# Gated local and latent attention block with ternary feed-forward network

A Trainium2 kernel in raw Bass, and a series of changes to it. Each change is traced through the code, then its result is given.

The kernel takes sixteen sequences of 512 tokens through banded local attention and attention over latents, mixes the two by a gate, and adds an output projection, a normalisation and a ternary feed-forward network with Gelu. TensorE interleaves the second half of sequence i with the projections of sequence i + 2, in the order of `SECOND_HALF`, and buffers such as `Qs`, `Ks`, `rem` and `Vp` have one copy per parity. Before the scores of a sequence, the Vector engine reduces row maxima, splits them into two parts in `nmax_pair`, and SP moves them into two rows of `Qs` by `move_max`. Ordering between engines is by explicit semaphores, most with counts that grow over the sequences; `f_vec` and `p_vec` chain dependent Vector instructions.

## The inputs

The reference program's inputs, by name, type and shape:

~~~text
L0_attn_x: float32 [16, 512, 256]
L0_attn_qkv_w: float32 [256, 768]
L0_attn_qkv_b: float32 [768]
L0_attn_rq_w: float32 [256, 64]
L0_attn_rq_b: float32 [64]
L0_attn_rkv_w: float32 [256, 128]
L0_attn_rkv_b: float32 [128]
L0_attn_rout_w: float32 [64, 256]
L0_attn_rout_b: float32 [256]
L0_attn_out_w: float32 [256, 256]
L0_attn_out_b: float32 [256]
L0_attn_gl_w: float32 [16, 1]
L0_attn_gr_w: float32 [16, 1]
L0_ffn_w_up: float32 [1024, 256]
L0_ffn_w_down: float32 [256, 1024]
~~~

## The kernel

This version passes the check below. Parts that the changes do not touch are left out, as marked.

~~~python
from contextlib import ExitStack
import numpy as np
import concourse.bass as bass
from concourse import mybir
ALU = mybir.AluOpType
ACT = mybir.ActivationFunctionType
F32 = mybir.dt.float32
BF16 = mybir.dt.bfloat16
F16 = mybir.dt.float16
X = mybir.AxisListType.X
RADD = bass.bass_isa.ReduceOp.add
P = 128
NEG = -1.0e30
EPS = 1e-5
B, S, D = 16, 512, 256
H, HD = 16, 16
LH, LHD, LAT = 4, 16, 64
LD = LH * LHD
F = 1024
NB = S // P
KT = D // P
FT = F // P
CHUNK = S // LAT
SCALE = float(HD) ** -0.5
LSCALE = float(LHD) ** -0.5
VW = HD + 2
VN = HD + 1
RW = D + H
PVW = 32
QPART = (0, 0, 0, 1, 1, 2)
KPART = (0, 1, 2, 0, 1, 0)
ROWS = HD * len(QPART)
STACKED = 16 * 2 * len(QPART)
EXC, PAD = ROWS, ROWS + 1
MAXR = ROWS + 2
KA, KB = ROWS + 2, ROWS + 4
GT = 32
NG = P // GT
BAND = GT + P
HG = H // 4
NU = HG * NB
NPT = 3
MH = 3
NM = -(-NB * H // MH)
A_STEPS = 16
A_OF = [[v for v in range(NM) if v * A_STEPS // NM == u] for u in range(A_STEPS + 2)]
G32 = S // GT
HALF = S // 2
NR = 3
TRAIL = 2
NP_VEC, NF_VEC = 5, 19
QK, LAT_RQ, LAT_RKV, LAT_SCORES, LAT_EXP, VALUES = 0, 4, 5, 6, 7, 9
LAT_NORM, LAT_T, LAT_O, REMOTE = 13, 15, 17, 18
NSTEP_P = REMOTE + NB // 2
GATE, OUT, NORM, XN_T, XN_HI, XN_LO, UP = 0, 1, 3, 5, 7, 8, 9
END = UP + FT
SECOND_HALF = (
    ("F", GATE), ("P", QK), ("P", QK + 1), ("P", QK + 2), ("F", OUT), ("P", QK + 3),
    ("F", OUT + 1), ("P", LAT_RQ), ("P", LAT_RKV), ("P", VALUES), ("P", LAT_SCORES), ("F", NORM),
    ("F", NORM + 1), ("P", LAT_EXP), ("P", VALUES + 1), ("F", XN_T), ("F", XN_T + 1), ("F", XN_HI),
    ("P", LAT_EXP + 1), ("F", XN_LO), ("P", VALUES + 2), ("F", UP), ("P", LAT_NORM), ("F", UP + 1),
    ("P", VALUES + 3), ("P", LAT_NORM + 1), ("F", UP + 2), ("F", UP + 3), ("P", LAT_T), ("P", LAT_T + 1),
    ("F", UP + 4), ("P", LAT_O), ("F", UP + 5), ("P", REMOTE), ("F", UP + 6), ("P", REMOTE + 1), ("F", UP + 7),
    ("F", END))
STEPS_P = [k for phase, k in SECOND_HALF if phase == "P"]
assert sorted(STEPS_P) == list(range(NSTEP_P))
assert [k for phase, k in SECOND_HALF if phase == "F"] == list(range(END + 1))
STAT_AT = 3
POOL_AT = ("F", UP + 6)
NORMALISE_AT = {("F", GATE): (0, 1), ("P", QK + 2): (2, 3)}
FIRST_HALF = NU + 2
R_RQ, R_RKV, R_LS, R_V, R_LT, R_LO, R_REM = 6, 7, 8, 10, 14, 16, 17
P_RESULTS = {k: [] for k in range(NSTEP_P)} | {LAT_RQ: [R_RQ], LAT_RKV: [R_RKV], LAT_O: [R_LO]}
# ... lines 74 to 76 left out
F_RESULTS = {OUT: [("F", 2)], OUT + 1: [("F", 3)], END: [("F", 14)]}
F_RESULTS |= {UP + f: [("F", 6 + f)] for f in range(FT)}
FOLD, PREP, EDGES, SUMS, TERNARY = 0, 1, 2, 3, 4
AHEAD = 3
# ... lines 81 to 92 left out
def order_of_second_half(i):
    order = []
    for phase, k in SECOND_HALF:
        if phase == "F" or i + 2 < B:
            order.append((phase, i if phase == "F" else i + 2, k))
        if i == B - 2 and (phase, k) == ("F", GATE):
            order += [("S", B - 1, u) for u in range(AHEAD)]
    return order + ([("A", i + 2, 0)] if i + 2 < B else []) + [("LAST", i, 0)]
# ... lines 101 to 117 left out
PROLOGUE = order_of_prologue()
# ... lines 119 to 134 left out
WORK_USE, P_USE, P_DONE = bank_uses()
class Seq:
    def __init__(self, i, par, half):
        self.i, self.par, self.half = i, par, half
        self.known = isinstance(i, int)
# ... lines 140 to 142 left out
    def next(self):
        return Seq(self.i + 1, 1 - self.par, self.half + self.par)
    def before(self):
        return Seq(self.i - 1, 1 - self.par, self.half - (1 - self.par))
    def second_next(self):
        return Seq(self.i + 2, self.par, self.half + 1)
    def third_next(self):
        return self.second_next().next()
def count(s, per, k):
    return s.i * per + (k + 1)
def work_use(s, phase, k):
    return WORK_USE[s.i, phase, k]
def p_use(s, result):
    return P_USE[s.i, result]
def place_of(h):
    return h % (H // 2) * 2 + h // (H // 2)
def score_use(s, u):
    return u % 2, s.i * (NU // 2) + u // 2
def over_sequences(body):
    for i in range(B):
        body(Seq(i, i % 2, i // 2))
def build(nc, x, x_t, qk_w, qk_b, v_w, v_b, rq_w, rq_b, rkv_w, rkv_b, rout_w, rout_b, rout_bg, out_w, out_b, gl_w, gr_w,
          up_t, down_t, out):
    with ExitStack() as ctx:
        def sb(name, shape, dt=F32):
            return ctx.enter_context(nc.sbuf_tensor(name, shape, dt))
        def sem(name):
            return ctx.enter_context(nc.semaphore(name))
# ... lines 171 to 224 left out
        h_sum = sb("h_sum", [P, S])
        o_q = sb("o_q", [P, KT, G32, 2, GT])
        gate = sb("gate", [P, 6, KT, G32, 2])
        ytok = sb("ytok", [P, NB, D])
        stats = sb("stats", [P, NB, 6])
# ... lines 230 to 247 left out
        work = ctx.enter_context(nc.psum_tensor("work", [P, 2, 512], F32))
        scores = ctx.enter_context(nc.psum_tensor("scores", [P, 2, 2, 512], F32))
        oacc = ctx.enter_context(nc.psum_tensor("oacc", [P, 2, 512], F32))
        parts_dram = nc.dram_tensor("parts_scratch", [3, 2, P, 2 * S], BF16, kind="Internal").ap()
# ... lines 252 to 278 left out
        part0 = sem("part0")
        part1 = sem("part1")
        part2 = sem("part2")
        parts_out = sem("parts_out")
        stacks_in = [sem(f"stacks_in{k}") for k in range(2)]
        lat_exp = sem("lat_exp")
        lat_norm = sem("lat_norm")
        s_full = [sem(f"s_full{k}") for k in range(2)]
        s_taken = [sem(f"s_taken{k}") for k in range(2)]
        nmax_vec = sem("nmax_vec")
        nmax_split = sem("nmax_split")
        nmax_in = [sem(f"nmax_in{k}") for k in range(2)]
        masked = sem("masked")
        pv_done = sem("pv_done")
        o_taken = sem("o_taken")
        rem_copied = sem("rem_copied")
        rem_turned = sem("rem_turned")
        gate_bias = sem("gate_bias")
        gate_ng = sem("gate_ng")
        f_vec = sem("f_vec")
        gate_z = sem("gate_z")
        gate_e = sem("gate_e")
        mix_part = sem("mix_part")
        mixT_in = sem("mixT_in")
        xn_T = sem("xn_T")
        xn_lo = sem("xn_lo")
        var_ready = sem("var_ready")
        rstd_ready = sem("rstd_ready")
        var2_ready = sem("var2_ready")
        rstd2_ready = sem("rstd2_ready")
        x1_ready = sem("x1_ready")
        fin_ready = sem("fin_ready")
        scale_ready = sem("scale_ready")
        xn_ready = sem("xn_ready")
        xn_hi = sem("xn_hi")
        h_act = sem("h_act")
        h_sq = sem("h_sq")
        h_hi_ready = sem("h_hi_ready")
        h_lo_ready = sem("h_lo_ready")
        down_done = sem("down_done")
        y2_ready = sem("y2_ready")
# ... lines 320 to 324 left out
        START = Seq(0, 0, 0), Seq(1, 1, 0)
        block = ctx.enter_context(nc.Block())
        def p_bank(bank):
            return scores[:, bank // 2, bank % 2, :]
# ... lines 329 to 332 left out
        def in_pairs(stack):
            flat = stack[:, :, :].rearrange("p h n -> p (h n)") if len(stack.shape) == 3 else stack[:, :]
            return flat.bitcast(F32)
        def in_blocks(rows):
            return rows.rearrange("p (b c) -> p b c", c=P)
        ONE_PAIR = float(np.array([0x3F803F80], np.uint32).view(np.float32)[0])
        def rows_of_all(v, n):
            return bass.AP(v.tensor, v.offset, [[0, P], [1, n]])
# ... lines 341 to 365 left out
        W_ALL, W_FF = 16 * len(loads), 16 * len(ff_loads)
        def wait_alone(eng, semaphore, value):
            eng.wait_ge(semaphore, value)
            eng.sem_inc(passed, 1)
        @block.sync
        def _(sp):
            xs = x.rearrange("s (b p) d -> s p b d", p=P)
            xts = x_t.rearrange("s (t p) n -> s p t n", p=P)
            outs = out.rearrange("s (b p) d -> s p b d", p=P)
            def of_seq(t, i):
                return t[i] if isinstance(i, int) else t[bass.ds(i, 1)].squeeze(0)
            def load_x(s):
                if s.i >= 2:
# ... lines 379 to 381 left out
                    wait_alone(sp, pooled_in, count(gone, 1, 0))
                sp.dma_start(xTs[s.par][:, :, :], of_seq(xts, s.i)).then_inc(x_in[s.par], 16)
            def load_xres(s):
                if not s.first:
# ... lines 386 to 389 left out
            def restack(s):
                if not s.first:
                    wait_alone(sp, stacks_in[1 - s.par], (s.half + s.par) * STACKED)
                if s.i >= 2:
                    wait_alone(sp, pv_done, count(s, NU, -NU - 1))
                for k in range(2):
# ... lines 396 to 400 left out
                    for r in range(len(QPART)):
# ... lines 402 to 404 left out
                        sp.dma_start(stack, parts_dram[(QPART, KPART)[k][r], k].rearrange(
                            "(d h) n -> d (h n)", d=HD)).then_inc(stacks_in[s.par], 16)
            def move_max(s):
                wait_alone(sp, nmax_split, count(s, 1, 0))
                for j in range(2):
                    row = Qs[s.par][MAXR + j:MAXR + j + 1, :, :].rearrange("a h n -> a (h n)").rearrange(
                        "a (k r w) -> a k r w", k=2, w=P)
                    for g in range(NG):
                        quadrant = slice(g * GT, (g + 1) * GT)
                        for k in range(2):
                            sp.dma_start(row[:, k, :, quadrant], nmax_pair[quadrant, j, k * GT:(k + 1) * GT]
                                         ).then_inc(nmax_in[s.par], 16)
            def store_before(s):
                wait_alone(sp, y_ready, count(s, NB, -1))
                sp.dma_start(of_seq(outs, s.i - 1), y2[:, :, :]).then_inc(y_out, 16)
# ... lines 420 to 449 left out
        def _(pool):
            links = [0]
            def link(ins):
                links[0] += 1
                ins.then_inc(pool_chain, 1)
                pool.wait_ge(pool_chain, links[0])
# ... lines 456 to 461 left out
            link(pool.memset(diag[:, :], 1.0))
            for half in range(2):
                rows = slice(half * LD, half * LD + LD)
                link(pool.affine_select(out=diag[rows, :], in_=diag[rows, :],
                                        compare_op=ALU.is_ge, fill=0.0, base=0,
# ... lines 467 to 477 left out
            def rest_of_consts():
# ... lines 479 to 481 left out
                link(pool.memset(live[:, :, :], 1.0))
                for g in range(NG):
                    rows = slice(g * GT, (g + 1) * GT)
                    link(pool.affine_select(out=mask_band[rows, 0, :], in_=mask_band[rows, 0, :],
# ... lines 486 to 515 left out
                    pool.tensor_tensor(parts[:, 2, t, :], qk_rest[:, t, :], parts[:, 1, t, :],
                                       ALU.subtract).then_inc(part2, 1)
                if QK <= k < QK + 4 and (s.i < 2 or k < QK + 3):
                    last_parts(k - QK)
                if k == LAT_RKV and s.i >= 2:
                    last_parts(3)
            def mask(s, u):
                pt = Pt[:, u % NPT, :, :]
                slot, k = score_use(s, u)
                wait_alone(pool, s_taken[slot], k + 1)
                ins = pool.affine_select(out=pt[:, :, 0:P], in_=pt[:, :, 0:P], compare_op=ALU.is_gt,
                                         fill=0.0, base=0, pattern=[[0, 4], [1, P]], channel_multiplier=-1)
                if u % NB < NB - 1:
                    ins = pool.affine_select(out=pt[:, :, P:2 * P], in_=pt[:, :, P:2 * P],
                                             compare_op=ALU.is_ge, fill=0.0, base=0,
                                             pattern=[[0, 4], [-1, P]], channel_multiplier=1)
                ins.then_inc(masked, 1)
            def f_step(s, k):
                if k == GATE:
                    for i in range(2):
                        if i == 0:
                            pool.wait_ge(gate_ng, count(s, 1, 0))
                        of_half = rem[:, s.par, :, i * G32 // 2:(i + 1) * G32 // 2, :].rearrange(
                            "p t b (m d) -> p t (b m) d", m=2)
                        ng = gate[:, 2, :, i * G32 // 2:(i + 1) * G32 // 2, :].rearrange("p t b m -> p t (b m)")
                        pool.tensor_tensor(of_half, of_half, ng.unsqueeze(3).to_broadcast([P, KT, G32, HD]),
                                           ALU.mult).then_inc(mix_part, 1)
                if OUT <= k < OUT + 2:
                    pool.wait_ge(var_ready, count(s, 2, k - OUT))
                    blocks = slice(2 * (k - OUT), 2 * (k - OUT) + 2)
                    pool.tensor_tensor(rs[:, 0:3, blocks], rs[:, 3:6, blocks], power[:, :, 0:2], ALU.pow
                                       ).then_inc(rstd_ready, 1)
                if k == XN_HI:
                    pool.wait_ge(rstd_ready, count(s, 2, 1))
                    for b in range(NB):
                        pool.tensor_scalar(x1[:, b, :], ytok[:, b, :], mv[:, b, 0:1], rs[:, 2, b:b + 1],
                                           ALU.subtract, ALU.mult).then_inc(x1_ready, 1)
                if UP <= k < END:
                    t = k - UP
                    pool.wait_ge(h_hi_ready, count(s, FT, t))
                    if t >= NR:
                        pool.wait_ge(down_done, count(s, FT, t - NR))
                    pool.tensor_tensor(h_lo[:, t % NR, :], hbuf[:, t % 2, :], h_hi[:, t % NR, :],
                                       ALU.subtract).then_inc(h_lo_ready, 1)
                if k == END:
                    pool.wait_ge(ssq_mean, count(s, 1, 0))
                    pool.tensor_tensor(hr[:, 1, :], hr[:, 0, :], power[:, 0, :], ALU.pow).then_inc(hroot, 1)
# ... lines 563 to 575 left out
            def add_bias(s, b):
                if b == 0:
                    pool.wait_ge(xres_in, count(s, 1, 0) * 16)
                pool.tensor_tensor(xres[:, b, :], xres[:, b, :], bout[:, :], ALU.add).then_inc(xres_done, 1)
            def finish_before(s):
                pool.wait_ge(var2_ready, count(s, 1, -1))
                pool.tensor_tensor(fin[:, 0, :], fin[:, 2, :], power[:, 2, :], ALU.pow).then_inc(rstd2_ready, 1)
# ... lines 583 to 685 left out
            def f_step(s, k):
                if k == GATE:
                    act.wait_ge(gate_z, count(s, 1, 0))
                    nc.scalar.activation(gate[:, 1, :, :, :], gate[:, 0, :, :, :], ACT.Tanh, scale=0.5
                                         ).then_inc(gate_e, 1)
                if NORM <= k < NORM + 2:
                    if k == NORM:
                        slot, n = work_use(s, "F", 3)
                        act.wait_ge(w_full[slot], n + 1)
                    act.wait_ge(scale_ready, count(s, 2, k - NORM))
                    for b in range(2 * (k - NORM), 2 * (k - NORM) + 2):
                        nc.scalar.activation(xn[:, b, :], ytok[:, b, :], ACT.Identity, scale=rs[:, 7, b:b + 1],
                                             bias=nbias[:, b:b + 1]).then_inc(xn_ready, 1)
                if k == XN_HI:
                    for t in range(KT):
                        act.wait_ge(xn_T, count(s, KT, t))
                        nc.scalar.activation(xnT[:, 0, t, :], oacc[:, t, :], ACT.Copy).then_inc(xn_hi, 1)
                if UP <= k < END:
                    t = k - UP
                    slot, n = work_use(s, "F", 6 + t)
                    act.wait_ge(w_full[slot], n + 1)
                    if t >= 2:
                        act.wait_ge(h_lo_ready, count(s, FT, t - 2))
                        act.wait_ge(h_sq, count(s, FT, t - 2))
                    gelu = nc.scalar.activation(hbuf[:, t % 2, :], work[:, slot, :], ACT.Gelu)
                    if t == 0:
                        gelu.then_inc(w_taken[slot], 1)
                        act.wait_ge(w_taken[slot], n + 1)
                    else:
                        gelu.then_inc(h_act, 1)
                        act.wait_ge(h_act, count(s, FT - 1, t - 1))
                    nc.scalar.activation(h_sum[:, :] if t == 0 else work[:, slot, :], hbuf[:, t % 2, :],
                                         ACT.Square).then_inc(h_sq, 1)
# ... lines 719 to 757 left out
        def _(dve):
            links = [0]
            def link(ins):
                links[0] += 1
                ins.then_inc(vec_chain, 1)
                dve.wait_ge(vec_chain, links[0])
# ... lines 764 to 802 left out
            def below(k):
                link(nc.vector.tensor_scalar(ternary[k], nat[k], alpha[:, 6 + k:7 + k], None, ALU.is_lt))
            def above(k, cols):
                return nc.vector.scalar_tensor_tensor(out=ternary[k][:, cols], in0=nat[k][:, cols],
                                                      scalar=alpha[:, k:k + 1], in1=ternary[k][:, cols],
                                                      op0=ALU.is_gt, op1=ALU.subtract)
            def ternary_down(part):
# ... lines 810 to 814 left out
                if part == 2:
                    above(1, slice(half, 2 * half)).then_inc(tern, 1)
            p_links = [0]
            f_links = [0]
            def p_mark(ins):
                p_links[0] += 1
                ins.then_inc(p_vec, 1)
            def p_done(s, ins):
                p_mark(ins)
                dve.wait_ge(p_vec, count(s, NP_VEC, p_links[0] - 1))
            def pool_chunks(s):
                dve.wait_ge(x_in[s.par], (s.half + 1) * 16)
                if s.i >= 2:
                    bank, n = p_use(s.before(), R_RKV)
# ... lines 829 to 833 left out
            def p_step(s, k):
                def take(u):
                    bank, n = p_use(s, u)
                    dve.wait_ge(p_full[bank], n + 1)
                    return bank, n
                if k == LAT_SCORES:
                    p_links[0] = 0
                if QK <= k < QK + 4:
# ... lines 842 to 844 left out
                    nc.vector.scalar_tensor_tensor(out=qk_rest[:, t, :], in0=p_bank(bank),
                                                   scalar=bqk[:, t:t + 1], in1=parts[:, 0, t, :],
                                                   op0=ALU.add, op1=ALU.subtract).then_inc(p_taken[bank], 1)
                if k == QK + 1 and s.i < 2:
                    pool_chunks(s)
                if k == LAT_RKV:
                    bank, n = take(R_RKV)
                    dve.wait_ge(bd_ready, count(s, 1, 0))
                    for i in range(2):
# ... lines 854 to 856 left out
                        ins = nc.vector.scalar_tensor_tensor(out=rv_bd[rows, :, i * LHD:(i + 1) * LHD],
                                                             in0=of_head[:, :, i, :], scalar=1.0 / CHUNK,
                                                             in1=bias[:, :, i, :], op0=ALU.mult, op1=ALU.add)
                    ins.then_inc(p_taken[bank], 1)
                if LAT_EXP <= k < LAT_EXP + 2:
# ... lines 862 to 869 left out
                    nc.vector.tensor_tensor(
                        lat_p[:, blocks, :, :].rearrange("p b h l -> p (b h) l"),
                        p_bank(bank).rearrange("p (g l) -> p g l", l=LAT),
                        lat_st[:, 0, blocks, :].rearrange("p b h -> p (b h)").unsqueeze(2).to_broadcast(
                            [P, 2 * LH, LAT]), ALU.add).then_inc(p_taken[bank], 1)
                def take_values(b):
                    bank, n = take(R_V + b)
                    of_heads = Vp[:, s.par, b, 0:H * VW].rearrange("p (h d) -> p h d", d=VW)
                    nc.vector.tensor_tensor(of_heads[:, :, 0:VN],
                                            p_bank(bank)[:, 0:H * VN].rearrange("p (h d) -> p h d", d=VN),
                                            bv[:, :, :], ALU.add).then_inc(p_taken[bank], 1)
                if VALUES <= k < VALUES + NB and (k != VALUES + 1 or s.i < 2):
                    take_values(k - VALUES)
# ... lines 883 to 886 left out
                if k == LAT_NORM:
                    if s.first:
                        dve.wait_ge(consts, 3)
                    dve.wait_ge(lat_exp, count(s, 2, 1))
                    p_done(s, nc.vector.tensor_reduce(st[1], flat, X, ALU.add))
                    p_done(s, nc.vector.reciprocal(st[2], st[1]))
                    p_done(s, nc.vector.tensor_tensor(st[1], st[2], live[:, :, :].rearrange("p b h -> p (b h)"),
                                                      ALU.mult))
                    assert p_links[0] == NP_VEC
                if k == LAT_NORM + 1:
                    nc.vector.tensor_tensor(flat, flat, st[1].unsqueeze(2).to_broadcast([P, NB * LH, LAT]),
                                            ALU.mult).then_inc(lat_norm, 1)
                if k == REMOTE:
                    dve.wait_ge(rem_copied, count(s, 2, 0))
                    for t in range(KT):
                        ins = nc.vector.transpose(rem[:, s.par, t, :, :].rearrange("p b d -> p (b d)"), remT[:, t, :])
                    ins.then_inc(rem_turned, 1)
                if k == REMOTE + 1:
                    dve.wait_ge(rem_copied, count(s, 2, 1))
                    nc.vector.transpose(remg[:, s.par, :, :].rearrange("p b d -> p (b d)"), remgT[:, :]
                                        ).then_inc(rem_turned, 1)
            def maxima(s, v):
                slot, k = work_use(s, "A", v)
                dve.wait_ge(w_full[slot], k + 1)
                first, n = MH * v, min(MH, NB * H - MH * v)
                nc.vector.tensor_reduce(nmax[:, first:first + n],
                                        work[:, slot, 0:n * BAND].rearrange("p (h c) -> p h c", h=n),
                                        X, ALU.max, negate=True).then_inc(w_taken[slot], 1)
            def split_maxima(s):
                for v in (NM - 2, NM - 1):
                    slot, k = work_use(s, "A", v)
                    dve.wait_ge(w_taken[slot], k + 1)
                if not s.first:
                    dve.wait_ge(nmax_in[1 - s.par], (s.half + s.par) * 16 * 4 * NG)
                nc.vector.transpose(nmaxT[:, :], nmax[:, :]).then_inc(nmax_vec, 1)
                dve.wait_ge(nmax_vec, count(s, 2, 0))
                nc.vector.tensor_copy(nmax_pair[:, 0, :], nmaxT[:, :]).then_inc(nmax_vec, 1)
                dve.wait_ge(nmax_vec, count(s, 2, 1))
                nc.vector.tensor_tensor(nmax_pair[:, 1, :], nmaxT[:, :], nmax_pair[:, 0, :], ALU.subtract
                                        ).then_inc(nmax_split, 1)
            def take_o(s, hg):
                dve.wait_ge(pv_done, count(s, NU, NB * hg + NB - 1))
                nc.vector.transpose(o_q[:, hg // 2, :, hg % 2, :],
                                    oacc[:, hg % 2, :].rearrange("p (b d) -> p b d", d=GT)).then_inc(o_taken, 1)
            def f_step(s, k):
                def mark(ins):
                    f_links[0] += 1
                    ins.then_inc(f_vec, 1)
                def sync():
                    dve.wait_ge(f_vec, count(s, NF_VEC, f_links[0] - 1))
                def done(ins):
                    mark(ins)
                    sync()
                def take(u):
                    slot, n = work_use(s, "F", u)
                    dve.wait_ge(w_full[slot], n + 1)
                    return slot, n
                if k == GATE:
                    f_links[0] = 0
                    take_o(s, HG - 1)
                    dve.wait_ge(o_taken, count(s, HG, HG - 1))
                    z, e, ng, r, a, half_r = (gate[:, j, :, :, :].rearrange("p t b m -> p (t b m)")
                                              for j in range(6))
                    of_heads = o_q[:, :, :, :, :].rearrange("p t b m d -> p (t b m) d")
                    done(nc.vector.tensor_tensor(a, of_heads[:, :, VN],
                                                 dead[:, :, :, :].rearrange("p t b m -> p (t b m)"), ALU.add))
                    done(nc.vector.reciprocal(r, a))
                    done(nc.vector.tensor_tensor(a, of_heads[:, :, HD], r, ALU.mult))
                    dve.wait_ge(rem_turned, count(s, 2, 1))
                    for t in range(KT):
                        of_t = [gate[:, j, t, :, :].rearrange("p (i b) m -> p i b m", i=2) for j in (0, 4)]
                        remote = remg[:, s.par, :, :].rearrange("p b (i r) -> p i b r", i=2)
                        ins = nc.vector.tensor_tensor(of_t[0], of_t[1], remote[:, :, :, 2 * t:2 * t + 2], ALU.add)
                    ins.then_inc(gate_z, 1)
                    mark(nc.vector.tensor_scalar(half_r, r, 0.5, None, ALU.mult))
                    dve.wait_ge(gate_e, count(s, 1, 0))
                    nc.vector.tensor_scalar(ng, e, -0.5, 0.5, ALU.mult, ALU.add).then_inc(gate_ng, 1)
                    sync()
                    done(nc.vector.scalar_tensor_tensor(out=a, in0=e, scalar=1.0, in1=half_r,
                                                        op0=ALU.add, op1=ALU.mult))
                    def of_half(t4, i):
                        return t4[:, :, i * G32 // 2:(i + 1) * G32 // 2]
                    for i in range(2):
                        mark(nc.vector.tensor_tensor(
                            mixed[:, i, :, :].rearrange("p t (k d) -> p t k d", d=HD),
                            of_half(o_q, i)[:, :, :, :, 0:HD].rearrange("p t b m d -> p t (b m) d"),
                            of_half(gate[:, 4, :, :, :], i).rearrange("p t b m -> p t (b m)").unsqueeze(3
                                ).to_broadcast([P, KT, G32, HD]), ALU.mult))
                    sync()
                    for i in range(2):
                        dve.wait_ge(mix_part, count(s, 2, i))
                        done(nc.vector.tensor_tensor(mixed[:, i, :, :], mixed[:, i, :, :],
                                                     of_half(rem[:, s.par, :, :, :], i).rearrange(
                                                         "p t b d -> p t (b d)"), ALU.add))
                        nc.vector.transpose(mixT[:, i, :, :].rearrange("p t n -> p (t n)"),
                                            mixed[:, i, :, :].rearrange("p t n -> p (t n)")).then_inc(mixT_in, 1)
                if OUT <= k < OUT + 2:
                    if k == OUT:
                        dve.wait_ge(xres_done, count(s, NB, NB - 1))
                    t = k - OUT
                    slot, n = take(2 + t)
                    blocks = slice(2 * t, 2 * t + 2)
                    nc.vector.tensor_tensor(ytok[:, blocks, :].rearrange("p b d -> p (b d)"),
                                            work[:, slot, :],
                                            xres[:, blocks, :].rearrange("p b d -> p (b d)"), ALU.add
                                            ).then_inc(w_taken[slot], 1)
                    dve.wait_ge(w_taken[slot], n + 1)
                    for b in range(2 * t, 2 * t + 2):
                        ins = nc.vector.bn_stats(stats[:, b, :], ytok[:, b, :])
# ... lines 996 to 998 left out
                    done(ins)
                    nc.vector.tensor_tensor(rs[:, 3:6, blocks], mv[:, blocks, 1].unsqueeze(1).to_broadcast([P, 3, 2]),
                                            eps3[:, :, blocks], ALU.add).then_inc(var_ready, 1)
                if NORM <= k < NORM + 2:
                    t = k - NORM
                    blocks = slice(2 * t, 2 * t + 2)
                    dve.wait_ge(rstd_ready, count(s, 2, t))
                    done(nc.vector.scalar_tensor_tensor(out=rs[:, 6, blocks], in0=rs[:, 0, blocks], scalar=1e-8,
                                                        in1=rs[:, 1, blocks], op0=ALU.mult, op1=ALU.add))
                    done(nc.vector.reciprocal(rs[:, 7, blocks], rs[:, 6, blocks]))
                    nc.vector.scalar_tensor_tensor(out=nbias[:, blocks], in0=mv[:, blocks, 0], scalar=-1.0,
                                                   in1=rs[:, 7, blocks], op0=ALU.mult, op1=ALU.mult
                                                   ).then_inc(scale_ready, 1)
                if k == XN_LO:
# ... lines 1013 to 1016 left out
                if UP <= k < END:
# ... lines 1018 to 1026 left out
                    if t > 0:
# ... lines 1028 to 1030 left out
                        dve.wait_ge(h_sq, count(s, FT, t))
                        nc.vector.tensor_tensor(h_sum[:, :], h_sum[:, :], work[:, slot, :], ALU.add
                                                ).then_inc(w_taken[slot], 1)
                if k == END:
                    slot, n = take(14)
                    nc.vector.tensor_scalar(hr[:, 0, :], work[:, slot, 0:NB], 1.0 / F, None, ALU.mult
                                            ).then_inc(w_taken[slot], 1)
                    dve.wait_ge(w_taken[slot], n + 1)
                    dve.sem_inc(ssq_mean, 1)
                if k == END + 1:
                    dve.wait_ge(hroot, count(s, 1, 0))
                    dve.wait_ge(x1_ready, count(s, NB, NB - 1))
                    done(nc.vector.tensor_scalar(hr[:, 2, :], hr[:, 1, :], 1e-8, None, ALU.add))
                    done(nc.vector.reciprocal(hr[:, 3, :], hr[:, 2, :]))
                    if not s.first:
                        dve.wait_ge(y_out, count(s, 1, -1) * 16)
                    dve.wait_ge(down_done, count(s, FT, FT - 1))
                    for b in range(NB):
                        ins = nc.vector.scalar_tensor_tensor(
                            out=y2[:, b, :], in0=oacc[:, b // 2, (b % 2) * D:(b % 2 + 1) * D],
                            scalar=hr[:, 3, b:b + 1], in1=x1[:, b, :], op0=ALU.mult, op1=ALU.add)
                    ins.then_inc(y2_ready, 1)
                    assert f_links[0] == NF_VEC, f_links
            def finish_before(s, u):
# ... lines 1055 to 1058 left out
                if u == NB:
# ... lines 1060 to 1063 left out
                    dve.wait_ge(y2_vec, count(s, NB + 1, -1))
                    nc.vector.tensor_scalar(fin[:, 2, :], mv[:, :, 1], EPS, None, ALU.add).then_inc(var2_ready, 1)
                if u == NB + 2:
                    dve.wait_ge(rstd2_ready, count(s, 1, -1))
                    nc.vector.scalar_tensor_tensor(out=fin[:, 1, :], in0=mv[:, :, 0], scalar=-1.0, in1=fin[:, 0, :],
                                                   op0=ALU.mult, op1=ALU.mult).then_inc(fin_ready, 1)
            def body(s):
                for u in range(FIRST_HALF):
# ... lines 1072 to 1108 left out
        def _(pe):
            def work_bank(s, phase, u):
                slot, k = work_use(s, phase, u)
                if not (isinstance(k, int) and k == 0):
                    pe.wait_ge(w_taken[slot], k)
                return slot
# ... lines 1115 to 1121 left out
            def product(out, lhs, rhs, n=KT):
                for t in range(n):
                    mm = nc.tensor.matmul(out, lhs(t), rhs(t), start=(t == 0), stop=(t == n - 1))
                return mm
            def p_taken_by(s, *us):
                for u in us:
                    bank, n = p_use(s, u)
                    pe.wait_ge(p_taken[bank], n + 1)
            def p_step(s, k):
                xT = xTs[s.par]
                if k == QK:
                    pe.wait_ge(x_in[s.par], (s.half + 1) * 16)
                if QK <= k < QK + 4:
                    c = k - QK
# ... lines 1136 to 1161 left out
                if k == LAT_SCORES:
# ... lines 1163 to 1172 left out
                    for i in range(2):
                        for c in range(2):
                            o = p_bank(banks[i])[:, c * LH * LAT:(c + 1) * LH * LAT]
                            mm = nc.tensor.matmul(o.rearrange("p (h l) -> p h l", h=LH), identb[:, :],
                                                  lat_mask[:, 2 * i + c, :].unsqueeze(1).to_broadcast([P, LH, LAT]),
                                                  start=False, stop=(c == 1), skip_group_check=True)
                        mm.then_inc(p_full[banks[i]], 1)
# ... lines 1180 to 1219 left out
            def max_scores(s, v):
                if v == 0:
                    pe.wait_ge(stacks_in[s.par], (s.half + 1) * STACKED)
                if v == 0 and s.i < 2:
                    if s.first:
                        pe.wait_ge(q_consts, 1)
                        pe.wait_ge(consts, 3)
                    else:
                        pe.wait_ge(stack_consts, 32)
                        pe.wait_ge(ones_set, 1)
                q, kk = Qs[s.par], Ks[s.par]
                slot = work_bank(s, "A", v)
                first, n = MH * v, min(MH, NB * H - MH * v)
                for i in range(n):
                    h, b = (first + i) // NB, (first + i) % NB
                    for g in range(NG):
                        at = b * P + g * GT
                        nc.tensor.matmul(work[g * GT:(g + 1) * GT, slot, i * BAND:(i + 1) * BAND],
                                         q[0:KA, h, at:at + GT], kk[0:KA, h * S + at:h * S + at + BAND],
                                         start=(i == 0), stop=False, skip_group_check=True)
                for g in range(NG):
                    o = work[g * GT:(g + 1) * GT, slot, 0:n * BAND].rearrange("p (h c w) -> p h c w", h=n, w=GT)
                    mm = nc.tensor.matmul(o[:, :, 0:NG + 1:NG, :], identb[:, g * GT:(g + 1) * GT],
                                          mask_band[:, :, :].unsqueeze(1).to_broadcast([P, n, 2, GT]),
                                          start=False, stop=True, skip_group_check=True)
                mm.then_inc(w_full[slot], 1)
            def scores_T(s, u):
                q, kk = Qs[s.par], Ks[s.par]
                hg, j = u // NB, u % NB
                slot, k = score_use(s, u)
                if u == 0:
                    pe.wait_ge(nmax_in[s.par], (s.half + 1) * 16 * 4 * NG)
                    if s.first:
                        pe.wait_ge(q_consts, 2)
                if u < 2 and not s.last:
                    for bank in (2 * slot, 2 * slot + 1):
                        pe.wait_ge(p_taken[bank], P_DONE[s.i + 1][bank])
                if not (isinstance(k, int) and k == 0):
                    pe.wait_ge(s_taken[slot], k)
                w = 2 * P if j < NB - 1 else P
                for c in range(4):
                    place = place_of(4 * hg + c)
                    key = P + place * S + j * P
                    for g in range(NG):
                        lo, hi = g * GT, min(g * GT + BAND, w)
                        mm = nc.tensor.matmul(
                            scores[g * GT:(g + 1) * GT, slot, c // 2,
                                   (c % 2) * 2 * P + lo:(c % 2) * 2 * P + hi],
                            kk[0:KB, key + lo:key + lo + GT],
                            q[0:KB, place, j * P + lo:j * P + hi], start=True, stop=True)
                mm.then_inc(s_full[slot], 1)
            def weigh(s, v):
# ... lines 1272 to 1278 left out
                for c in range(4):
                    h = 4 * hg + c
                    mm = nc.tensor.matmul(oacc[c * PVW:(c + 1) * PVW, hg % 2, j * P:j * P + w],
                                          Vp[:, s.par, j, h * VW:h * VW + PVW],
                                          Pt[:, v % NPT, c, 0:w], start=(j == 0), stop=(j == NB - 1),
                                          skip_group_check=True)
# ... lines 1285 to 1297 left out
            def f_step(s, k):
                if OUT <= k < OUT + 2:
                    c = k - OUT
                    pe.wait_ge(mixT_in, count(s, 2, c))
                    slot = work_bank(s, "F", 2 + c)
                    for b in range(2 * c, 2 * c + 2):
                        mm = product(work[:, slot, (b % 2) * D:(b % 2 + 1) * D],
                                     lambda t: mixT[:, c, t, (b % 2) * P:(b % 2 + 1) * P], lambda t: wout[:, t, :])
                    mm.then_inc(w_full[slot], 1)
                if XN_T <= k < XN_T + 2:
                    for b in range(2 * (k - XN_T), 2 * (k - XN_T) + 2):
                        pe.wait_ge(xn_ready, count(s, NB, b))
                        for t in range(KT):
                            mm = nc.tensor.transpose(oacc[:, t, b * P:(b + 1) * P],
                                                     xn[:, b, t * P:(t + 1) * P], ident[:, :])
                            if b == NB - 1:
                                mm.then_inc(xn_T, 1)
                if k == UP:
                    if s.first:
                        pe.wait_ge(tern, 1)
                    slots = [work_bank(s, "F", 6 + f) for f in range(2)]
                    for part in range(2):
                        for f in range(2):
                            for t in range(KT):
                                if f == 0:
                                    pe.wait_ge((xn_hi, xn_lo)[part], count(s, KT, t))
                                mm = nc.tensor.matmul(work[:, slots[f], :], wup_t[:, t, f * P:(f + 1) * P],
                                                      xnT[:, part, t, :], start=(part == 0 and t == 0),
                                                      stop=(part == 1 and t == KT - 1))
                            if part == 1:
                                mm.then_inc(w_full[slots[f]], 1)
                if UP + 2 <= k < END:
                    f = k - UP
                    slot = work_bank(s, "F", 6 + f)
                    for part in range(2):
                        for t in range(KT):
                            mm = nc.tensor.matmul(work[:, slot, :], wup_t[:, t, f * P:(f + 1) * P],
                                                  xnT[:, part, t, :], start=(part == 0 and t == 0),
                                                  stop=(part == 1 and t == KT - 1))
                    mm.then_inc(w_full[slot], 1)
                    down(s, f - TRAIL)
                if k == END:
                    for f in range(FT - TRAIL, FT):
                        if f == FT - 1:
                            last_slot, n = work_use(s, "F", 6 + FT - 1)
                            pe.wait_ge(w_taken[last_slot], n + 1)
                            slot = work_bank(s, "F", 14)
                            for b in range(NB):
                                mm = nc.tensor.matmul(work[:, slot, b:b + 1], h_sum[:, b * P:(b + 1) * P],
                                                      ones_col[:, :], start=True, stop=True)
                            mm.then_inc(w_full[slot], 1)
                        else:
                            down(s, f)
# ... lines 1351 to 1363 left out
            def body(s):
                near = {s.i: s, s.i + 1: s.next(), s.i + 2: s.second_next()}
                for phase, i, k in order_of_attention(s.i) + order_of_second_half(s.i):
                    step(phase, near[i], k)
# ... lines 1368 to 1394 left out
    def by_quadrant(rows):
        return rows.reshape((KT, 2, 4, HD) + rows.shape[1:]).swapaxes(1, 2).reshape(rows.shape)
# ... lines 1397 to 1409 left out
def kernel(**inputs):
# ... lines 1411 to 1414 left out
    for name, value in laid_out(inputs).items():
        a = np.ascontiguousarray(value)
        arrays[name] = a
        args.append(nc.dram_tensor(name, a.shape, mybir.dt.from_np(a.dtype), kind="ExternalInput").ap())
    out = nc.dram_tensor("y", (B, S, D), F32, kind="ExternalOutput").ap()
# ... lines 1420 to 1423 left out
~~~

## The check

Each version is built for the chip and then run in the instruction-level simulator with its race detector on. The run must end, and the outputs must be finite and agree with the reference within bounds. A version can fail by a data race (a PSUM bank conflict among them), a semaphore race, a deadlock, NaN or inf, wrong values, a read of memory that it has not written, or a refusal by the build. The simulator fills memory that was never written with NaN and refuses most reads of bytes that still belong to an earlier tile.

## Change 1, to the kernel above

This one passes the check and is taken as given; a later change starts from it.

~~~diff
--- before.py
+++ after.py
@@ -917,7 +917,7 @@
                     slot, k = work_use(s, "A", v)
                     dve.wait_ge(w_taken[slot], k + 1)
                 if not s.first:
-                    dve.wait_ge(nmax_in[1 - s.par], (s.half + s.par) * 16 * 4 * NG)
+                    dve.wait_ge(nmax_in[1 - s.par], (s.half + s.par) * 16 * 2 * NG)
                 nc.vector.transpose(nmaxT[:, :], nmax[:, :]).then_inc(nmax_vec, 1)
                 dve.wait_ge(nmax_vec, count(s, 2, 0))
                 nc.vector.tensor_copy(nmax_pair[:, 0, :], nmaxT[:, :]).then_inc(nmax_vec, 1)
~~~

## Change 2, to the kernel above

~~~diff
--- before.py
+++ after.py
@@ -48,7 +48,7 @@
 HALF = S // 2
 NR = 3
 TRAIL = 2
-NP_VEC, NF_VEC = 5, 19
+NP_VEC, NF_VEC = 5, 22
 QK, LAT_RQ, LAT_RKV, LAT_SCORES, LAT_EXP, VALUES = 0, 4, 5, 6, 7, 9
 LAT_NORM, LAT_T, LAT_O, REMOTE = 13, 15, 17, 18
 NSTEP_P = REMOTE + NB // 2
@@ -294,11 +294,9 @@
         rem_copied = sem("rem_copied")
         rem_turned = sem("rem_turned")
         gate_bias = sem("gate_bias")
-        gate_ng = sem("gate_ng")
         f_vec = sem("f_vec")
         gate_z = sem("gate_z")
         gate_e = sem("gate_e")
-        mix_part = sem("mix_part")
         mixT_in = sem("mixT_in")
         xn_T = sem("xn_T")
         xn_lo = sem("xn_lo")
@@ -531,15 +529,6 @@
                                              pattern=[[0, 4], [-1, P]], channel_multiplier=1)
                 ins.then_inc(masked, 1)
             def f_step(s, k):
-                if k == GATE:
-                    for i in range(2):
-                        if i == 0:
-                            pool.wait_ge(gate_ng, count(s, 1, 0))
-                        of_half = rem[:, s.par, :, i * G32 // 2:(i + 1) * G32 // 2, :].rearrange(
-                            "p t b (m d) -> p t (b m) d", m=2)
-                        ng = gate[:, 2, :, i * G32 // 2:(i + 1) * G32 // 2, :].rearrange("p t b m -> p t (b m)")
-                        pool.tensor_tensor(of_half, of_half, ng.unsqueeze(3).to_broadcast([P, KT, G32, HD]),
-                                           ALU.mult).then_inc(mix_part, 1)
                 if OUT <= k < OUT + 2:
                     pool.wait_ge(var_ready, count(s, 2, k - OUT))
                     blocks = slice(2 * (k - OUT), 2 * (k - OUT) + 2)
@@ -960,7 +949,7 @@
                     ins.then_inc(gate_z, 1)
                     mark(nc.vector.tensor_scalar(half_r, r, 0.5, None, ALU.mult))
                     dve.wait_ge(gate_e, count(s, 1, 0))
-                    nc.vector.tensor_scalar(ng, e, -0.5, 0.5, ALU.mult, ALU.add).then_inc(gate_ng, 1)
+                    mark(nc.vector.tensor_scalar(ng, e, -0.5, 0.5, ALU.mult, ALU.add))
                     sync()
                     done(nc.vector.scalar_tensor_tensor(out=a, in0=e, scalar=1.0, in1=half_r,
                                                         op0=ALU.add, op1=ALU.mult))
@@ -972,9 +961,11 @@
                             of_half(o_q, i)[:, :, :, :, 0:HD].rearrange("p t b m d -> p t (b m) d"),
                             of_half(gate[:, 4, :, :, :], i).rearrange("p t b m -> p t (b m)").unsqueeze(3
                                 ).to_broadcast([P, KT, G32, HD]), ALU.mult))
-                    sync()
-                    for i in range(2):
-                        dve.wait_ge(mix_part, count(s, 2, i))
+                        half_rem = of_half(rem[:, s.par, :, :, :], i).rearrange("p t b (m d) -> p t (b m) d", m=2)
+                        mark(nc.vector.tensor_tensor(
+                            half_rem, half_rem, of_half(gate[:, 2, :, :, :], i).rearrange(
+                                "p t b m -> p t (b m)").unsqueeze(3).to_broadcast([P, KT, G32, HD]), ALU.mult))
+                        sync()
                         done(nc.vector.tensor_tensor(mixed[:, i, :, :], mixed[:, i, :, :],
                                                      of_half(rem[:, s.par, :, :, :], i).rearrange(
                                                          "p t b d -> p t (b d)"), ALU.add))
@@ -1248,7 +1239,7 @@
                 hg, j = u // NB, u % NB
                 slot, k = score_use(s, u)
                 if u == 0:
-                    pe.wait_ge(nmax_in[s.par], (s.half + 1) * 16 * 4 * NG)
+                    pe.wait_ge(nmax_in[s.par], (s.half + 1) * 16 * 2 * NG)
                     if s.first:
                         pe.wait_ge(q_consts, 2)
                 if u < 2 and not s.last:
~~~

The multiply of `rem` by the gate moves from Pool to the Vector engine, `gate_ng` and `mix_part` go, `NF_VEC` becomes 22, and the `nmax_in` wait in `scores_T` counts `16 * 2 * NG`. Two things are to be checked: whether the `f_vec` marks total `NF_VEC` and order each `rem` product before its add, and whether all maxima rows of `Qs` have landed when `scores_T` reads them.

In `GATE` the Vector engine made 9 marks: three `done` calls on `a` and `r`, `half_r`, the `done` on `a`, two `mixed` products and two adds. The new code also marks `ng` and the two `half_rem` products, which gives 12. The other 10 marks of the 19 are untouched, so the total is 22, as `NF_VEC` and the closing assert require. In each half, `sync()` stands between the `half_rem` product and the add that reads `rem`. This place holds.

`move_max` issues 2 x 4 x 2 = 16 transfers, each adding 16 to `nmax_in[s.par]`, so 256 per sequence. They fill rows 98 and 99 of `Qs`, and `scores_T` reads both through `q[0:KB]`, as `KB` is 100. Its wait for sequence 0 now asks for 128.

The sixteen transfers follow a single `nmax_split` wait, and the Trainium skill's page "DMA: Bandwidth & Descriptors" states that completion is not FIFO per issuing engine. Different subsets of them can therefore add up to 128. TensorE can pass while pieces of either row are still missing, which is a semaphore race.

Verdict: it fails with a semaphore race.

Result: the version failed with a semaphore race.

~~~text
SemaphoreRace: PE (I-10004) waits for semaphore $150 nmax_in0 >= 128, which can be met by SP (I-152) (incremented it to 16), SP (I-153) (incremented it to 32), SP (I-154) (incremented it to 48), SP (I-155) (incremented it to 64), SP (I-156) (incremented it to 80), SP (I-157) (incremented it to 96), SP (I-158) (incremented it to 112), SP (I-159) (incremented it to 128) and also by SP (I-158) (incremented it to 112), SP (I-159) (incremented it to 128), SP (I-160) (incremented it to 144), SP (I-161) (incremented it to 160), SP (I-162) (incremented it to 176), SP (I-163) (incremented it to 192), SP (I-164) (incremented it to 208), SP (I-165) (incremented it to 224): on hardware the wait may pass after either.
~~~

## Change 3, on top of change 1

~~~diff
--- before.py
+++ after.py
@@ -48,7 +48,7 @@
 HALF = S // 2
 NR = 3
 TRAIL = 2
-NP_VEC, NF_VEC = 5, 19
+NP_VEC, NF_VEC = 5, 22
 QK, LAT_RQ, LAT_RKV, LAT_SCORES, LAT_EXP, VALUES = 0, 4, 5, 6, 7, 9
 LAT_NORM, LAT_T, LAT_O, REMOTE = 13, 15, 17, 18
 NSTEP_P = REMOTE + NB // 2
@@ -294,11 +294,9 @@
         rem_copied = sem("rem_copied")
         rem_turned = sem("rem_turned")
         gate_bias = sem("gate_bias")
-        gate_ng = sem("gate_ng")
         f_vec = sem("f_vec")
         gate_z = sem("gate_z")
         gate_e = sem("gate_e")
-        mix_part = sem("mix_part")
         mixT_in = sem("mixT_in")
         xn_T = sem("xn_T")
         xn_lo = sem("xn_lo")
@@ -531,15 +529,6 @@
                                              pattern=[[0, 4], [-1, P]], channel_multiplier=1)
                 ins.then_inc(masked, 1)
             def f_step(s, k):
-                if k == GATE:
-                    for i in range(2):
-                        if i == 0:
-                            pool.wait_ge(gate_ng, count(s, 1, 0))
-                        of_half = rem[:, s.par, :, i * G32 // 2:(i + 1) * G32 // 2, :].rearrange(
-                            "p t b (m d) -> p t (b m) d", m=2)
-                        ng = gate[:, 2, :, i * G32 // 2:(i + 1) * G32 // 2, :].rearrange("p t b m -> p t (b m)")
-                        pool.tensor_tensor(of_half, of_half, ng.unsqueeze(3).to_broadcast([P, KT, G32, HD]),
-                                           ALU.mult).then_inc(mix_part, 1)
                 if OUT <= k < OUT + 2:
                     pool.wait_ge(var_ready, count(s, 2, k - OUT))
                     blocks = slice(2 * (k - OUT), 2 * (k - OUT) + 2)
@@ -960,7 +949,7 @@
                     ins.then_inc(gate_z, 1)
                     mark(nc.vector.tensor_scalar(half_r, r, 0.5, None, ALU.mult))
                     dve.wait_ge(gate_e, count(s, 1, 0))
-                    nc.vector.tensor_scalar(ng, e, -0.5, 0.5, ALU.mult, ALU.add).then_inc(gate_ng, 1)
+                    mark(nc.vector.tensor_scalar(ng, e, -0.5, 0.5, ALU.mult, ALU.add))
                     sync()
                     done(nc.vector.scalar_tensor_tensor(out=a, in0=e, scalar=1.0, in1=half_r,
                                                         op0=ALU.add, op1=ALU.mult))
@@ -972,9 +961,11 @@
                             of_half(o_q, i)[:, :, :, :, 0:HD].rearrange("p t b m d -> p t (b m) d"),
                             of_half(gate[:, 4, :, :, :], i).rearrange("p t b m -> p t (b m)").unsqueeze(3
                                 ).to_broadcast([P, KT, G32, HD]), ALU.mult))
-                    sync()
-                    for i in range(2):
-                        dve.wait_ge(mix_part, count(s, 2, i))
+                        half_rem = of_half(rem[:, s.par, :, :, :], i).rearrange("p t b (m d) -> p t (b m) d", m=2)
+                        mark(nc.vector.tensor_tensor(
+                            half_rem, half_rem, of_half(gate[:, 2, :, :, :], i).rearrange(
+                                "p t b m -> p t (b m)").unsqueeze(3).to_broadcast([P, KT, G32, HD]), ALU.mult))
+                        sync()
                         done(nc.vector.tensor_tensor(mixed[:, i, :, :], mixed[:, i, :, :],
                                                      of_half(rem[:, s.par, :, :, :], i).rearrange(
                                                          "p t b d -> p t (b d)"), ALU.add))
~~~

The multiply of `rem` by the gate moves from Pool to the Vector engine under `f_vec`, `gate_ng` and `mix_part` are removed, and `NF_VEC` becomes 22. Two things are to be checked: whether the marks in the Vector `f_step` total `NF_VEC` and order each `rem` product before its add, and whether every remaining access on Pool and Vector stays ordered without the two removed semaphores.

`GATE` made 9 marks and now makes 12: `ng` is marked, and so is one `half_rem` product per half. The 10 marks elsewhere in `f_step` stay, so the sum is 22 = `NF_VEC`. The Trainium skill's page "VectorE: DVE Perf Modes" says that the DRAIN does not make a Vector read after a Vector write safe, and that a semaphore does. Here `sync()` after `ng` covers 5 marks before any product reads it, and `sync()` after the first `half_rem` covers 8 before its add. The second half waits for 11. Both products are ordered.

`rem[:, s.par]` is written in `REMOTE`, and `GATE` waits for `rem_turned` at `count(s, 2, 1)` first. Its rewrite for sequence i + 2 stands after `("F", GATE)` in `SECOND_HALF`, behind the `done` adds.

Pool's remaining branches keep their own waits: `var_ready`, `rstd_ready`, `h_hi_ready` with `down_done`, and `ssq_mean`. In its `f_step` Vector takes Pool's results through `xres_done`, `rstd_ready`, `x1_ready` and `hroot`, and its `x1_ready` wait at `END + 1` also covers Pool's read of `ytok` before the next sequence overwrites it.

Verdict: it passes the check.

Result: the version passed the check.

## Change 4, to the kernel above

~~~diff
--- before.py
+++ after.py
@@ -1248,7 +1248,7 @@
                 hg, j = u // NB, u % NB
                 slot, k = score_use(s, u)
                 if u == 0:
-                    pe.wait_ge(nmax_in[s.par], (s.half + 1) * 16 * 4 * NG)
+                    pe.wait_ge(nmax_in[s.par], (s.half + 1) * 16 * 2 * NG)
                     if s.first:
                         pe.wait_ge(q_consts, 2)
                 if u < 2 and not s.last:
~~~

In `scores_T`, the TensorE wait on `nmax_in[s.par]` before the first scores of a sequence counts `16 * 2 * NG` per sequence instead of `16 * 4 * NG`. Two things are to be checked: whether all the `MAXR` rows of `Qs` that `move_max` writes have landed before the matmuls read `q[0:KB]`, and whether the `nmax_pair` reads are finished when `split_maxima` next writes it.

For each sequence `move_max` loops over 2 values of `j`, 4 of `g` and 2 of `k`: 16 transfers, each with `.then_inc(nmax_in[s.par], 16)`, 256 in total. `MAXR` is 98, so they fill rows 98 and 99 of `Qs[s.par]`, and `scores_T` reads both in `q[0:KB]` with `KB` = 100. At sequence 0 the wait now asks for `1 * 16 * 2 * 4` = 128.

One `nmax_split` wait releases all sixteen transfers. The Trainium skill's page "DMA: Bandwidth & Descriptors" states that completion is not FIFO per issuing engine and that transfers sharing a semaphore can fill each other's count. One set of eight can reach 128, and so can another, while the rest still write. Even if the eight with `j` = 0 came first, row 99 would be open. The wait does not determine whose data has landed: a semaphore race, and on a chip a possible read of stale rows.

`nmax_pair` is rewritten by `split_maxima` of sequence 1, whose own wait still asks for 256 on `nmax_in[0]`, all sixteen transfers. That place holds.

Verdict: it fails with a semaphore race.

Result: the version failed with a semaphore race.

~~~text
SemaphoreRace: PE (I-10036) waits for semaphore $150 nmax_in0 >= 128, which can be met by SP (I-152) (incremented it to 16), SP (I-153) (incremented it to 32), SP (I-154) (incremented it to 48), SP (I-155) (incremented it to 64), SP (I-156) (incremented it to 80), SP (I-157) (incremented it to 96), SP (I-158) (incremented it to 112), SP (I-159) (incremented it to 128) and also by SP (I-158) (incremented it to 112), SP (I-159) (incremented it to 128), SP (I-160) (incremented it to 144), SP (I-161) (incremented it to 160), SP (I-162) (incremented it to 176), SP (I-163) (incremented it to 192), SP (I-164) (incremented it to 208), SP (I-165) (incremented it to 224): on hardware the wait may pass after either.
~~~
